# A change to a kernel

A Trainium2 kernel in raw Bass. Each change is traced through the code before it is run; then its result is given, and at the end why.

## The inputs

From the reference program:

~~~python
kernel_name = 'mk_conv_seq_d2_conv_nhwc128_r4_410a8e'
~~~

The reference program's inputs, by name, type and shape:

~~~text
x: float32 [1, 128, 128, 32]
L0_conv_ln1_w: float32 [32]
L0_conv_ln1_b: float32 [32]
L0_conv_left1: float32 [32, 32]
L0_conv_left2: float32 [32, 32]
L0_conv_right1: float32 [32, 32]
L0_conv_right2: float32 [32, 32]
L0_conv_ln2_w: float32 [32]
L0_conv_ln2_b: float32 [32]
L0_conv_out_w: float32 [32, 32]
L0_conv_gate: float32 [32, 32]
L1_conv_W_left: float32 [32, 32]
L1_conv_b_left: float32 [32]
L1_conv_W_right: float32 [32, 32]
L1_conv_b_right: float32 [32]
L1_conv_W_gate: float32 [32, 32]
L1_conv_b_gate: float32 [32]
L1_conv_W_eq: float32 [32, 32]
L1_conv_b_eq: float32 [32]
L1_conv_W_out: float32 [32, 32]
L1_conv_b_out: float32 [32]
L1_conv_ln_scale: float32 [32]
L1_conv_ln_bias: float32 [32]
~~~

## The kernel

This version passes the check below. Parts that the changes do not touch are left out, as marked.

~~~python
import concourse.bass as bass
from concourse import mybir
from contextlib import ExitStack
P = 128
CH = 32
GRP = P // CH
CHUNKS = 8
SPC = P // CHUNKS
COLS = SPC * CH
BLK = COLS // P
EPS = 1e-5
MATS = ["left1", "right1", "left2", "right2", "gate0", "out0", "wleft", "weq", "wgate", "wright", "wout"]
VECS = ["ln1_w", "ln1_b", "ln2_w", "ln2_b", "b_left", "b_eq", "b_right", "b_gate", "b_out"]
ROWS = ["ln_scale", "ln_bias"]
SUMS1 = [(0, 8), (8, 16), (16, 32), (32, 48), (48, 64), (64, 96), (96, 112), (112, 128)]
ROOTS1 = [(0, 8), (8, 16), (16, 32), (32, 48), (48, 64), (64, 96), (96, 128)]
TURNS = [(0, 8), (8, 16)] + [(16 * n, 16 * n + 16) for n in range(1, 8)]
OWN_CENTRE = 1
WARM_UP = 10
POOL_SQ = 6
FIRST2 = 3 * SPC
GATE0_BANK = [0, 1, 3, 4, 5, 6, 7, 3]
GATES_FIRST = 2
ROOTS3 = [(0, 2), (2, 4), (4, 6), (6, 7), (7, 8)]
ROOT3_AT = {5: 0, 7: 1, 9: 2}
SCALE_AT = {6: [0], 7: [1], 8: [2], 9: [3]}
BIAS_AT = {7: [0], 8: [1], 9: [2, 3]}
def place(tokens, lo, hi):
    rest = tokens.rearrange("p (m q) c -> p m q c", q=SPC // 2)
    if hi - lo < SPC:
        c, h = lo // SPC, lo % SPC // (SPC // 2)
        return rest[:, 2 * c:2 * c + 2, GRP * h:GRP * h + GRP]
    return rest[:, 2 * lo // SPC:2 * hi // SPC]
def arrived(b):
    lo, hi = SUMS1[b]
    return 32 * max(1, (hi - lo) // SPC)
def holding(ranges, s):
    return next(n for n, (lo, hi) in enumerate(ranges) if lo <= s < hi)
def pair_layers(nc, x, weights, rows, out):
    fp32, fp32r = mybir.dt.float32, mybir.dt.float32r
    ALU, ACT, AX = mybir.AluOpType, mybir.ActivationFunctionType, mybir.AxisListType
    x_tok_dram = x[0].rearrange("s r c -> r s c")
    out_tok_dram = out[0].rearrange("s r c -> r s c")
    n_w = weights.shape[1]
    with ExitStack() as ctx:
        def sb(name, shape, dt=fp32):
            return ctx.enter_context(nc.sbuf_tensor(name, shape, dt))
        def sem(name):
            return ctx.enter_context(nc.semaphore(name))
        w_rep = sb("w_rep", [P, n_w])
        row_rep = sb("row_rep", [P, len(ROWS), CH])
        mask = sb("mask", [P, GRP, CH])
        ident = sb("ident", [P, P])
        centre_blk = sb("centre_blk", [P, P])
# ... lines 55 to 57 left out
        out0_raw_blk = sb("out0_raw_blk", [P, P])
        out0_scaled = sb("out0_scaled", [P, CH])
        out0_blk = sb("out0_blk", [P, P])
        q_bias = sb("q_bias", [P, 1])
# ... lines 62 to 65 left out
        leq_bias = sb("leq_bias", [P, 1])
        gate1_bias = sb("gate1_bias", [P, 1])
# ... lines 68 to 71 left out
        right_bias = sb("right_bias", [P, 1])
# ... lines 73 to 75 left out
        x_tok = sb("x_tok", [P, P, CH])
        xc = sb("xc", [P, P, CH])
        sq = sb("sq", [P, P, CH])
# ... lines 79 to 85 left out
        acc_q = sb("acc_q", [P, 2, 4, P])
        gT = sb("gT", [P, CHUNKS, COLS])
        st = sb("st", [P, 3, P])
        sums1 = sb("sums1", [P, 4, P])
        std = sb("std", [P, 3, P])
        rstd = sb("rstd", [P, 3, P])
        eps = sb("eps", [P, 1])
# ... lines 93 to 105 left out
        bank = ctx.enter_context(nc.psum_tensor("bank", [P, 8, COLS], fp32))
        def vec(name):
            i = len(MATS) * CH + VECS.index(name)
            return w_rep[:, i:i + 1]
        def mat(name):
            i = MATS.index(name) * CH
            return w_rep[:, i:i + CH]
        x_in = [sem(f"x_in{b}") for b in range(len(SUMS1))]
        w_in, r_in, x_out = sem("w_in"), sem("r_in"), sem("x_out")
        zeroed, consts, blocks, centre_ready = sem("zeroed"), sem("consts"), sem("blocks"), sem("centre_ready")
        out0_scaled_ready, wprod, out0_ready = sem("out0_scaled_ready"), sem("wprod"), sem("out0_ready")
        wout_centred = sem("wout_centred")
        sum1, minus1, sumsq1, diff1 = sem("sum1"), sem("minus1"), sem("sumsq1"), sem("diff1")
        mean1, centred1_pool, squared1 = sem("mean1"), sem("centred1_pool"), sem("squared1")
        var1, root1, rstd1 = sem("var1"), sem("root1"), sem("rstd1")
        xn_ready, xn_pool = sem("xn_ready"), sem("xn_pool")
        lr_blk_ready, centre0 = sem("lr_blk_ready"), sem("centre0")
        step, eps_set, warm = sem("step"), sem("eps_set"), sem("warm")
        proj_split, x1_high_ready, x1_low_ready = sem("proj_split"), sem("x1_high_ready"), sem("x1_low_ready")
        bo_ps, biases = sem("bo_ps"), sem("biases")
# ... lines 126 to 142 left out
        TT, Q, XT, L, G, RS, Y = 0, 1, 2, 3, 4, 5, 6
        SCALED = Q
        def halves(cols, lo, hi):
            v = cols.rearrange("p (n h k) -> p n (h k)", n=2, h=2)
            if hi - lo == SPC:
                return v
            h = lo % SPC // (SPC // 2)
            return v[:, :, h * P:(h + 1) * P]
        def even_first(features):
            return features.rearrange("p e (q n) -> p n q e", n=2)
        def stat(row, lo, hi):
            return place(row.rearrange("p (s a) -> p s a", a=1), lo, hi)
        def each_feature(row, lo, hi):
            v = stat(row, lo, hi)
            return v.to_broadcast([P, v.shape[1], v.shape[2], CH])
        def in_order(bank_, j):
            n, h = divmod(j, 2)
            return bank_.rearrange("p (h g n c) -> p h n g c", h=2, g=GRP, n=2)[:, h, n]
        block = ctx.enter_context(nc.Block())
        @block.sync
        def _(sp):
            for b, (lo, hi) in enumerate(SUMS1):
                for first in range(lo, hi, SPC):
                    last = min(first + SPC, hi)
                    for n in range(2):
                        sp.dma_start(place(x_tok[:], first, last)[:, n], x_tok_dram[:, first + n:last:2, :]
                                     ).then_inc(x_in[b], 16)
            for c in range(CHUNKS - 1):
                s = slice(c * SPC, (c + 1) * SPC)
                sp.wait_ge(final, c + 1)
                sp.dma_start(out_tok_dram[:, s, :], sq[:, s, :]).then_inc(x_out, 16)
            s = slice(P - SPC // 2, P)
            sp.wait_ge(last_half, 2)
            sp.dma_start(out_tok_dram[:, s, :], sq[:, s, :]).then_inc(x_out, 16)
            sp.wait_ge(x_out, 16 * CHUNKS)
        @block.gpsimd
        def _(pool):
            nc.gpsimd.memset(mask[:], 0.0).then_inc(zeroed, 1)
            nc.gpsimd.memset(ident[:], 0.0).then_inc(zeroed, 1)
            nc.gpsimd.memset(pair_mask[:], 0.0).then_inc(zeroed, 1)
            pool.wait_ge(zeroed, 3)
            nc.gpsimd.affine_select(out=ident[:], in_=ident[:], compare_op=ALU.not_equal, fill=1.0,
                                    base=0, pattern=[[-1, P]], channel_multiplier=1).then_inc(consts, 1)
            for g in range(GRP):
                pool.wait_ge(consts, 1 + g)
                nc.gpsimd.memset(mask[g * CH:(g + 1) * CH, g, :], 1.0).then_inc(consts, 1)
            for g in range(GRP):
                pool.wait_ge(consts, 1 + GRP + g)
                nc.gpsimd.memset(pair_mask[g * CH:(g + 1) * CH, g % 2, :], 1.0).then_inc(consts, 1)
            def centre(b):
                lo, hi = SUMS1[b]
                pool.wait_ge(mean1, b + 1)
                nc.gpsimd.tensor_tensor(place(xc[:], lo, hi), place(x_tok[:], lo, hi),
                                        each_feature(sums1[:, 0], lo, hi),
                                        ALU.subtract).then_inc(centred1_pool, 1)
            def normalise1(n):
                lo, hi = TURNS[n]
                pool.wait_ge(rstd1, holding(ROOTS1, lo) + 1)
                pool.wait_ge(centred1_pool, holding(SUMS1, lo) + 1 - OWN_CENTRE)
                nc.gpsimd.tensor_tensor(place(xc[:], lo, hi), place(xc[:], lo, hi),
                                        each_feature(rstd[:, 0], lo, hi), ALU.mult).then_inc(xn_pool, 1)
            def block_diagonal(dst, src):
                nc.gpsimd.tensor_tensor(dst.rearrange("p (g c) -> p g c", g=GRP),
                                        src.rearrange("p (a c) -> p a c", a=1).to_broadcast([P, GRP, CH]),
                                        mask[:], ALU.mult).then_inc(blocks, 1)
            pool.wait_ge(consts, 1 + 2 * GRP)
            pool.wait_ge(w_in, 16)
            nc.gpsimd.tensor_scalar(out0_scaled[:], mat("out0"), vec("ln2_w"), None, ALU.mult
                                    ).then_inc(out0_scaled_ready, 1)
            block_diagonal(out0_raw_blk[:], mat("out0"))
            nc.gpsimd.tensor_tensor(lr_blk[:],
                                    w_rep[:, 0:4 * CH].rearrange("p (a m c) -> p a m c", a=1, m=4)
                                    .to_broadcast([P, 2, 4, CH]),
                                    pair_mask[:].rearrange("p g (a c) -> p g a c", a=1).to_broadcast([P, 2, 4, CH]),
                                    ALU.mult).then_inc(lr_blk_ready, 1)
            centre(1)
            for b in range(2, 6):
                centre(b)
                normalise1(b - 1)
            normalise1(5)
            normalise1(6)
            for b in (6, 7):
                centre(b)
            for n in (7, 8):
                normalise1(n)
            block_diagonal(gate0_blk[:], mat("gate0"))
            nc.gpsimd.tensor_tensor(leq[:], mat("wleft"), mat("weq"), ALU.add).then_inc(pool_step, 1)
            nc.gpsimd.tensor_tensor(leq_bias[:], vec("b_left"), vec("b_eq"), ALU.add).then_inc(pool_step, 1)
            pool.wait_ge(pool_step, 2)
            block_diagonal(leq_blk[:], leq[:])
            block_diagonal(gate1_blk[:], mat("wgate"))
            block_diagonal(right_blk[:], mat("wright"))
            pool.wait_ge(wout_centred, 1)
            block_diagonal(wout_blk[:], wout_c[:])
            pool.wait_ge(r_in, 16)
            pool.wait_ge(blocks, 6)
            for dst, blk in ((centre_scaled, centre_blk), (wout_scaled, wout_blk)):
                nc.gpsimd.tensor_tensor(dst[:].rearrange("p (g c) -> p g c", g=GRP),
                                        blk[:].rearrange("p (g c) -> p g c", g=GRP),
                                        row_rep[:, 0:1, :].to_broadcast([P, GRP, CH]),
                                        ALU.mult).then_inc(out_scaled, 1)
            for n, blk in enumerate((leq_blk, gate1_blk)):
                nc.gpsimd.tensor_copy(proj_high[:, n], blk[:]).then_inc(proj_split, 1)
            pool.wait_ge(proj_split, 2)
            for n, blk in enumerate((leq_blk, gate1_blk)):
                nc.gpsimd.tensor_tensor(proj_low[:, n], blk[:], proj_high[:, n],
                                        ALU.subtract).then_inc(proj_split, 1)
            for b in range(1, POOL_SQ):
                pool.wait_ge(psq_ready, b + 1)
# ... lines 252 to 256 left out
            def normalise2(c):
                s = slice(c * SPC, (c + 1) * SPC)
                pool.wait_ge(rstd2, 1 if c * SPC < FIRST2 else 2)
                if c >= 2:
                    pool.wait_ge(tT_ps, c - 1)
                nc.gpsimd.tensor_tensor(place(t_tok[:, c % 2], 0, SPC), even_first(p_sb[:, :, s]),
                                        even_first(rstd[:, 1:2, s]).to_broadcast([P, 2, SPC // 2, CH]),
                                        ALU.mult).then_inc(t_ready, 1)
            def low1(c):
                pool.wait_ge(x1_high_ready, c + 1)
                if c >= 2:
                    pool.wait_ge(l_ps, c - 1)
                nc.gpsimd.tensor_tensor(x1_low[:, c % 2], x1T[:, c % 3], x1_high[:, c % 2],
                                        ALU.subtract).then_inc(x1_low_ready, 1)
# ... lines 271 to 279 left out
            def bias3(c):
                s = slice(c * SPC, (c + 1) * SPC)
                pool.wait_ge(scaled, c + 1)
                nc.gpsimd.tensor_tensor(sq[:, s, :], yn[:, s, :], row_rep[:, 1:2, :].to_broadcast([P, SPC, CH]),
                                        ALU.add).then_inc(final, 1)
            normalise2(1)
            for i in range(CHUNKS + 2):
# ... lines 287 to 297 left out
                bias3(c)
        @block.scalar
        def _(act):
            act.dma_start(w_rep[:], weights.rearrange("(a p) n -> a p n", a=1).to_broadcast([GRP, CH, n_w])
                          ).then_inc(w_in, 16)
            act.dma_start(row_rep[:], rows.rearrange("(a v) c -> a v c", a=1).to_broadcast([P, len(ROWS), CH])
                          ).then_inc(r_in, 16)
            def square1(b):
                lo, hi = SUMS1[b]
                act.wait_ge(x_in[b], arrived(b))
                nc.scalar.activation(place(sq[:], lo, hi), place(x_tok[:], lo, hi), ACT.Square).then_inc(squared1, 1)
            def root(layer, lo, hi, done):
                values, of = std[:, layer, lo:hi], st[:, layer, lo:hi]
                if layer == 0:
                    values, of = stat(std[:, 0], lo, hi), stat(st[:, 0], lo, hi)
                nc.scalar.activation(values, of, ACT.Sqrt, scale=1.0 / CH, bias=eps[:]).then_inc(done, 1)
            def root1_of(b):
                lo, hi = ROOTS1[b]
                act.wait_ge(var1, holding(SUMS1, hi - 1) + 1)
                root(0, lo, hi, root1)
            def affine1(n):
                lo, hi = TURNS[n]
                c = lo // SPC
                act.wait_ge(xnT_ps, n + 1)
                nc.scalar.activation(halves(xnT[:, c], lo, hi), halves(bank[:, n % 2], lo, hi), ACT.Identity,
                                     bias=vec("ln1_b"), scale=vec("ln1_w")).then_inc(xnT_ready, 1)
            def sigmoid_lr(c, h):
                j = 2 * c + h
                act.wait_ge(lr_ps, j + 1)
                if j >= 3:
                    act.wait_ge(lr_ready, j - 2)
                lo = 2 + 2 * (j % 3)
                src = bank[:, lo:lo + 2].rearrange("p b (s f) -> p (b s) f", f=4 * CH)
                nc.scalar.activation(sig_lr[:, j % 3].rearrange("p (s f) -> p s f", f=2 * CH),
                                     src[:, :, 0:2 * CH], ACT.Sigmoid).then_inc(lr_sig, 1)
            act.wait_ge(eps_set, 1)
            nc.scalar.activation(std[:, 0, 0:1], eps[:], ACT.Sqrt).then_inc(warm, 1)
            act.wait_ge(warm, 1)
            square1(0)
            square1(1)
            root1_of(0)
            square1(2)
            act.wait_ge(w_in, 16)
            affine1(0)
            root1_of(1)
            square1(3)
            root1_of(2)
            square1(4)
            affine1(1)
            root1_of(3)
            square1(5)
            affine1(2)
            root1_of(4)
            square1(6)
            root1_of(5)
            for c in range(CHUNKS):
                sigmoid_lr(c, 0)
                if c == 0:
                    affine1(3)
                elif c < CHUNKS - 2:
                    affine1(c + 3)
                sigmoid_lr(c, 1)
                if c == 0:
                    square1(7)
                if c == 2:
                    root1_of(6)
            for b in range(8):
                act.wait_ge(tri_ps, b + 1)
                src = bank[:, b].rearrange("p (e s) -> p e s", e=4)
                nc.scalar.activation(p_sb[:, 4 * b:4 * b + 4, :], src, ACT.Copy).then_inc(p_ready, 1)
                nc.scalar.activation(p_sq[:, 4 * b:4 * b + 4, :], src, ACT.Square).then_inc(psq_ready, 1)
            def gate0(c):
                act.wait_ge(g_ps, c + 1)
                nc.scalar.activation(gT[:, c], bank[:, GATE0_BANK[c]], ACT.Sigmoid).then_inc(g_ready, 1)
            for c in range(GATES_FIRST):
                gate0(c)
            act.wait_ge(var2, 1)
            root(1, 0, FIRST2, root2)
            def evacuate_tT(c):
                act.wait_ge(tT_ps, c + 1)
                if c >= 2:
                    act.wait_ge(q_ps, c - 1)
                nc.scalar.activation(tT[:, c % 2], bank[:, TT], ACT.Copy).then_inc(tT_ready, 1)
            def high1(c):
                act.wait_ge(x1_ready, BLK * (c + 1))
                if c >= 2:
                    act.wait_ge(l_ps, c - 1)
                nc.scalar.activation(x1_high[:, c % 2], x1T[:, c % 3], ACT.Copy).then_inc(x1_high_ready, 1)
            def sums_of_right(m):
                act.wait_ge(rs_ps, m + 1)
                nc.scalar.activation(rsum[:, 2 * m:2 * m + 2].rearrange("p c b -> p (c b)"),
                                     bank[:, RS, 0:2 * BLK], ACT.Identity,
                                     bias=right_bias[:]).then_inc(rs_ready, 1)
            def gate1(c):
                act.wait_ge(g1_ps, c + 1)
                if c >= 2:
                    act.wait_ge(oa_ready, c - 1)
                nc.scalar.activation(sig1[:, c % 2], bank[:, G], ACT.Sigmoid, bias=gate1_bias[:]
                                     ).then_inc(sig1_ready, 1)
            def evacuate_y(c):
                s = slice(c * SPC, (c + 1) * SPC)
                src = bank[:, Y + c % 2].rearrange("p (s c) -> p s c", c=CH)
                act.wait_ge(y_ps, c + 1)
                nc.scalar.activation(sq[:, s, :], src, ACT.Square).then_inc(ysq_ready, 1)
                nc.scalar.activation(y[:, s, :], src, ACT.Copy).then_inc(y_ready, 1)
            def root3_of(b):
                act.wait_ge(var3, ROOTS3[b][1])
                root(2, ROOTS3[b][0] * SPC, ROOTS3[b][1] * SPC, root3)
# ... lines 406 to 431 left out
            s = slice(P - SPC, P - SPC // 2)
            act.wait_ge(last_half, 1)
            act.dma_start(out_tok_dram[:, s, :], sq[:, s, :]).then_inc(half_out, 16)
            act.wait_ge(half_out, 16)
        @block.vector
        def _(dve):
            steps = [0]
            def link(instruction):
                steps[0] += 1
                instruction.then_inc(step, 1)
                dve.wait_ge(step, steps[0])
            def add_x(b):
                lo, hi = SUMS1[b]
                dve.wait_ge(x_in[b], arrived(b))
                nc.vector.tensor_reduce(stat(sums1[:, 1], lo, hi), place(x_tok[:], lo, hi), AX.X, ALU.add
                                        ).then_inc(sum1, 1)
            def mean(b):
                lo, hi = SUMS1[b]
                sums = stat(sums1[:, 1], lo, hi)
                dve.wait_ge(sum1, b + 1)
                nc.vector.tensor_scalar(stat(sums1[:, 0], lo, hi), sums, 1.0 / CH, None, ALU.mult).then_inc(mean1, 1)
                nc.vector.scalar_tensor_tensor(out=stat(sums1[:, 2], lo, hi), in0=sums, scalar=-1.0 / CH, in1=sums,
                                               op0=ALU.mult, op1=ALU.mult).then_inc(minus1, 1)
            def add_squares(b):
                lo, hi = SUMS1[b]
                dve.wait_ge(squared1, b + 1)
                nc.vector.tensor_reduce(stat(sums1[:, 3], lo, hi), place(sq[:], lo, hi), AX.X, ALU.add
                                        ).then_inc(sumsq1, 1)
            def difference(first, last):
                lo, hi = SUMS1[first][0], SUMS1[last][1]
                dve.wait_ge(minus1, last + 1)
                dve.wait_ge(sumsq1, last + 1)
                nc.vector.tensor_tensor(stat(st[:, 0], lo, hi), stat(sums1[:, 3], lo, hi), stat(sums1[:, 2], lo, hi),
                                        ALU.add).then_inc(diff1, last + 1 - first)
            def variance1(first, last):
                lo, hi = SUMS1[first][0], SUMS1[last][1]
                dve.wait_ge(diff1, last + 1)
                nc.vector.tensor_scalar(stat(st[:, 0], lo, hi), stat(st[:, 0], lo, hi), 0.0, None,
                                        ALU.max).then_inc(var1, last + 1 - first)
            def inverse1(b):
                lo, hi = ROOTS1[b]
                dve.wait_ge(root1, b + 1)
                nc.vector.reciprocal(stat(rstd[:, 0], lo, hi), stat(std[:, 0], lo, hi)).then_inc(rstd1, 1)
            def multiply_lr(c, h):
                j = 2 * c + h
                s = slice(c * SPC + h * SPC // 2, c * SPC + (h + 1) * SPC // 2)
                lo = 2 + 2 * (j % 3)
                src = bank[:, lo:lo + 2].rearrange("p b (s f) -> p (b s) f", f=4 * CH)
                dve.wait_ge(lr_sig, j + 1)
                nc.vector.tensor_tensor(lr[:, :, s].rearrange("p f s -> p s f"), src[:, :, 2 * CH:4 * CH],
                                        sig_lr[:, j % 3].rearrange("p (s f) -> p s f", f=2 * CH),
                                        ALU.mult).then_inc(lr_ready, 1)
            nc.vector.memset(eps[:], EPS).then_inc(eps_set, 1)
            dve.wait_ge(consts, 5)
            nc.vector.scalar_tensor_tensor(out=centre_blk[:], in0=mask[:].rearrange("p g c -> p (g c)"),
                                           scalar=-1.0 / CH, in1=ident[:], op0=ALU.mult,
                                           op1=ALU.add).then_inc(centre_ready, 1)
            add_x(0)
            mean(0)
            add_squares(0)
            difference(0, 0)
            variance1(0, 0)
            lo, hi = SUMS1[0]
            dve.wait_ge(mean1, 1)
            nc.vector.tensor_tensor(place(xc[:], lo, hi), place(x_tok[:], lo, hi),
                                    each_feature(sums1[:, 0], lo, hi), ALU.subtract).then_inc(centre0, 1)
            add_x(1)
            inverse1(0)
            mean(1)
            dve.wait_ge(centre0, 1)
            dve.wait_ge(rstd1, 1)
            nc.vector.tensor_tensor(place(xc[:], lo, hi), place(xc[:], lo, hi),
                                    each_feature(rstd[:, 0], lo, hi), ALU.mult).then_inc(xn_ready, 1)
            add_squares(1)
            add_x(2)
            difference(1, 1)
            mean(2)
            variance1(1, 1)
            add_squares(2)
            inverse1(1)
            difference(2, 2)
            dve.wait_ge(wprod, 1)
            nc.vector.tensor_tensor(out0_blk[:].rearrange("p (g c) -> p g c", g=GRP),
                                    bank[:, 7, 0:CH].rearrange("p (a c) -> p a c", a=1).to_broadcast([P, GRP, CH]),
                                    mask[:], ALU.mult).then_inc(out0_ready, 1)
            variance1(2, 2)
            nc.vector.tensor_copy(q_bias[:], bank[:, 7, CH:CH + 1]).then_inc(out0_ready, 1)
            add_x(3)
            inverse1(2)
            mean(3)
            add_squares(3)
            add_x(4)
            difference(3, 3)
            mean(4)
            variance1(3, 3)
            add_squares(4)
            inverse1(3)
            difference(4, 4)
            add_x(5)
            variance1(4, 4)
            mean(5)
            add_squares(5)
            inverse1(4)
            difference(5, 5)
            variance1(5, 5)
            inverse1(5)
            for c in range(CHUNKS):
                multiply_lr(c, 0)
                if c == 1:
                    add_x(6)
                    add_x(7)
                    mean(6)
                    mean(7)
                multiply_lr(c, 1)
                if c == 1:
                    add_squares(6)
                    add_squares(7)
                    difference(6, 7)
                    variance1(6, 7)
                if c == 2:
                    inverse1(6)
                    dve.wait_ge(w_in, 16)
                    link(nc.vector.tensor_reduce(wout_mean[:], mat("wout"), AX.X, ALU.add))
                    link(nc.vector.tensor_scalar(wout_mean[:], wout_mean[:], 1.0 / CH, None, ALU.mult))
                    nc.vector.tensor_scalar(wout_c[:], mat("wout"), wout_mean[:], None, ALU.subtract
                                            ).then_inc(wout_centred, 1)
            dve.wait_ge(bo_ps, 1)
            dve.wait_ge(blocks, 5)
            nc.vector.tensor_tensor(leq_bias[:], leq_bias[:], bank[:, 1, 0:1], ALU.subtract).then_inc(biases, 1)
            nc.vector.tensor_tensor(gate1_bias[:], vec("b_gate"), bank[:, 1, 1:2], ALU.subtract).then_inc(biases, 1)
            link(nc.vector.tensor_tensor(right_bias[:], vec("b_right"), bank[:, 1, 2:3], ALU.subtract))
            nc.vector.tensor_scalar(right_bias[:], right_bias[:], float(P), None, ALU.mult).then_inc(biases, 1)
            def tick(instruction):
                steps[0] += 1
                instruction.then_inc(step, 1)
                return steps[0]
# ... lines 568 to 574 left out
            def add_last_p(s):
                nc.vector.tensor_tensor(acc_p[:, :, s], bank[:, 7].rearrange("p (e s) -> p e s", e=4)[:, :, s],
                                        acc_p[:, :, s], ALU.add).then_inc(p_added, 1)
            def variance2(s, added):
                q = tick(nc.vector.tensor_tensor(acc_q[:, 1, :, s], p_sq[:, 24:28, s], p_sq[:, 28:32, s], ALU.add))
# ... lines 580 to 620 left out
                    nc.vector.scalar_tensor_tensor(out=x1T[:, c % 3, b], in0=bank[:, XT, b], scalar=vec("b_out"),
                                                   in1=u[:, c % 2, b], op0=ALU.add, op1=ALU.add,
                                                   accum_out=x1_sum[:, c, j:j + 1]).then_inc(x1_ready, 1)
            def gated1(c):
                dve.wait_ge(l_ps, c + 1)
                dve.wait_ge(sig1_ready, c + 1)
                if c >= 2:
                    dve.wait_ge(oT_ready, c - 1)
                nc.vector.scalar_tensor_tensor(out=o_a[:, c % 2], in0=bank[:, L], scalar=leq_bias[:],
                                               in1=sig1[:, c % 2], op0=ALU.add, op1=ALU.mult).then_inc(oa_ready, 1)
            def variance3(c):
                s = slice(c * SPC, (c + 1) * SPC)
                dve.wait_ge(ysq_ready, c + 1)
                nc.vector.tensor_reduce(st[:, 2, s], sq[:, s, :], AX.X, ALU.add).then_inc(var3, 1)
            def inverse3(b):
                lo, hi = ROOTS3[b][0] * SPC, ROOTS3[b][1] * SPC
                dve.wait_ge(root3, b + 1)
                nc.vector.reciprocal(rstd[:, 2, lo:hi], std[:, 2, lo:hi]).then_inc(rstd3, 1)
# ... lines 639 to 647 left out
            def normalise3(c, lo, hi):
                dve.wait_ge(ys_ps, c - CHUNKS + 3)
                src = bank[:, SCALED + c % 2].rearrange("p (s c) -> p s c", c=CH)[:, lo - c * SPC:hi - c * SPC, :]
                nc.vector.tensor_tensor(yn[:, lo:hi, :], src,
                                        rstd[:, 2:3, lo:hi].rearrange("p a s -> p s a").to_broadcast([P, hi - lo, CH]),
                                        ALU.mult).then_inc(scaled, 1)
# ... lines 654 to 690 left out
        def _(pe):
            def transpose_xn(n):
                lo, hi = TURNS[n]
                if n < OWN_CENTRE:
                    pe.wait_ge(xn_ready, n + 1)
                else:
                    pe.wait_ge(xn_pool, n + 1 - OWN_CENTRE)
                if n >= 2:
                    pe.wait_ge(xnT_ready, n - 1)
                c = lo // SPC
                for j in range(BLK) if hi - lo == SPC else range(lo % SPC // (SPC // 2), BLK, 2):
                    s = c * SPC + j * GRP
                    last = nc.tensor.transpose(bank[:, n % 2, j * P:(j + 1) * P],
                                               xc[:, s:s + GRP, :].rearrange("p s c -> p (s c)"), ident[:])
                last.then_inc(xnT_ps, 1)
            def project_lr(c, h):
                j = 2 * c + h
                pe.wait_ge(xnT_ready, holding(TURNS, 8 * j) + 1)
                if j >= 3:
                    pe.wait_ge(lr_ready, j - 2)
                for n in range(2):
                    if j == 1 and n == 1:
                        transpose_xn(2)
                    k = 2 * n + h
                    for t in range(2):
                        half = slice(t * P // 2, (t + 1) * P // 2)
                        dst = bank[:, 2 + 2 * (j % 3) + t].rearrange("p (g n f) -> p n g f", g=2, n=2)[:, n]
                        last = nc.tensor.matmul(dst, xnT[half, c, k * P:(k + 1) * P],
                                                lr_blk[half].rearrange("p g m c -> p g (m c)"),
                                                start=True, stop=True, skip_group_check=True)
                last.then_inc(lr_ps, 1)
            pe.wait_ge(consts, 5)
            for _ in range(WARM_UP):
                nc.tensor.matmul(bank[:, 6, 0:P], ident[:], ident[:], start=True, stop=True)
            pe.wait_ge(centre_ready, 1)
            pe.wait_ge(out0_scaled_ready, 1)
            nc.tensor.matmul(bank[:, 7, 0:CH], centre_blk[:], out0_scaled[:], start=True, stop=True)
            pe.wait_ge(blocks, 1)
            nc.tensor.matmul(bank[:, 7, CH:CH + 1], out0_raw_blk[:], vec("ln2_b"), start=True, stop=True
                             ).then_inc(wprod, 1)
            transpose_xn(0)
            pe.wait_ge(lr_blk_ready, 1)
            for c in range(CHUNKS):
                if c == 1:
                    pe.wait_ge(out0_ready, 2)
                project_lr(c, 0)
                if c == 0:
                    transpose_xn(1)
                elif c < CHUNKS - 2:
                    transpose_xn(c + 3)
                project_lr(c, 1)
                if c == 0:
                    transpose_xn(3)
            pe.wait_ge(blocks, 6)
            pe.wait_ge(xnT_ready, len(TURNS))
            for n, blk in enumerate((leq_blk, gate1_blk, right_blk)):
                last = nc.tensor.matmul(bank[:, 1, n:n + 1], blk[:], vec("b_out"), start=True, stop=True)
            last.then_inc(bo_ps, 1)
            pe.wait_ge(lr_ready, 2 * CHUNKS)
            for e in range(CH):
                if e == 4:
                    pe.wait_ge(biases, 3)
                last = nc.tensor.matmul(bank[:, e // 4, (e % 4) * P:(e % 4 + 1) * P], lr[:, e, :], lr[:, CH + e, :],
                                        start=True, stop=True)
                if e % 4 == 3:
                    last.then_inc(tri_ps, 1)
            def project_gate0(c):
                b = GATE0_BANK[c]
                pe.wait_ge(psq_ready, b + 1)
                if b:
                    pe.wait_ge(p_added, b if b < 7 else 8)
                if b in GATE0_BANK[:c]:
                    pe.wait_ge(g_ready, GATE0_BANK.index(b) + 1)
                nc.tensor.matmul(bank[:, b], gate0_blk[:], xnT[:, c], start=True, stop=True).then_inc(g_ps, 1)
            def transpose_x(c):
                if c:
# ... lines 767 to 769 left out
                for j in range(BLK):
                    s = c * SPC + j * GRP
                    last = nc.tensor.transpose(bank[:, XT, j * P:(j + 1) * P],
                                               x_tok[:, s:s + GRP, :].rearrange("p s c -> p (s c)"), ident[:])
                last.then_inc(xT_ps, 1)
            for c in range(6):
                project_gate0(c)
# ... lines 777 to 789 left out
            def project_q(c):
                pe.wait_ge(tT_ready, c + 1)
                if c:
                    pe.wait_ge(x1_ready, BLK * (c - 1) + 1)
                else:
                    pe.wait_ge(g_ready, Q + 1)
                nc.tensor.matmul(bank[:, Q], out0_blk[:], tT[:, c % 2], start=True, stop=True).then_inc(q_ps, 1)
                if c:
                    transpose_x(c)
            def project_sums(m):
                pe.wait_ge(x1_ready, 2 * BLK * (m + 1))
                pe.wait_ge(rs_ready, m) if m else pe.wait_ge(g_ready, GATE0_BANK.index(RS) + 1)
                nc.tensor.matmul(bank[:, RS, 0:2 * BLK], right_blk[:],
                                 x1_sum[:, 2 * m:2 * m + 2].rearrange("p c b -> p (c b)"), start=True, stop=True
                                 ).then_inc(rs_ps, 1)
            def project_split(c, b, n, done):
                nc.tensor.matmul(bank[:, b], proj_high[:, n], x1_high[:, c % 2], start=True, stop=False)
                nc.tensor.matmul(bank[:, b], proj_low[:, n], x1_high[:, c % 2], start=False, stop=False)
                pe.wait_ge(x1_low_ready, c + 1)
                nc.tensor.matmul(bank[:, b], proj_high[:, n], x1_low[:, c % 2], start=False, stop=True
                                 ).then_inc(done, 1)
# ... lines 811 to 832 left out
            def project_y(c):
                b = Y + c % 2
                pe.wait_ge(oT_ready, c + 1)
                for j in range(BLK):
                    k = slice(j * P, (j + 1) * P)
                    last = nc.tensor.matmul(in_order(bank[:, b], j), oT[:, c % 2, k], wout_blk[:], start=False,
                                            stop=j == BLK - 1, skip_group_check=True)
                last.then_inc(y_ps, 1)
# ... lines 841 to 869 left out
def kernel(**inputs):
# ... lines 871 to 886 left out
    args = [nc.dram_tensor(n, v.shape, _mybir.dt.from_np(v.dtype), kind="ExternalInput").ap()
            for n, v in arrays.items()]
    args.append(nc.dram_tensor("out", a["x"].shape, _mybir.dt.float32, kind="ExternalOutput").ap())
# ... lines 890 to 893 left out
~~~

## The check

Each version is built for the chip and then run in the instruction-level simulator with its race detector on. The run must end, and the outputs must be finite and agree with the reference within bounds. A version can fail by a data race, a semaphore race, a deadlock, NaN or inf, wrong values, a read of memory that it has not written, or a refusal by the build. The simulator fills memory that was never written with NaN and refuses most reads of bytes that still belong to an earlier tile. The race detector takes semaphore waits and drains, with what follows from them, as order. Queue order serves between TensorE's matmuls and transposes, except in the row-tile case below; on another engine it does not order a compute instruction's write after an earlier compute instruction's read, whatever the distance. It also counts as data races, when nothing orders them, two engines on one PSUM bank and 32-partition quadrant, reads included; two matmuls from different row tiles of one tiling mode into one bank and quadrant; and two Pool instructions in which different Q7 cores both read or both write the same 16 partitions, the cores being counted from each operand's start partition. A wait on an engine's compute instruction covers its earlier compute instructions. Most reads of SBUF or PSUM bytes last written under another tensor's name are refused, padding included.

## Change 1, to the kernel above

~~~diff
--- before.py
+++ after.py
@@ -12,7 +12,7 @@
 MATS = ["left1", "right1", "left2", "right2", "gate0", "out0", "wleft", "weq", "wgate", "wright", "wout"]
 VECS = ["ln1_w", "ln1_b", "ln2_w", "ln2_b", "b_left", "b_eq", "b_right", "b_gate", "b_out"]
 ROWS = ["ln_scale", "ln_bias"]
-SUMS1 = [(0, 8), (8, 16), (16, 32), (32, 48), (48, 64), (64, 96), (96, 112), (112, 128)]
+SUMS1 = [(0, 8), (8, 16)] + [(16 * n, 16 * n + 16) for n in range(1, 8)]
 ROOTS1 = [(0, 8), (8, 16), (16, 32), (32, 48), (48, 64), (64, 96), (96, 128)]
 TURNS = [(0, 8), (8, 16)] + [(16 * n, 16 * n + 16) for n in range(1, 8)]
 OWN_CENTRE = 1
@@ -86,7 +86,7 @@
         acc_q = sb("acc_q", [P, 2, 4, P])
         gT = sb("gT", [P, CHUNKS, COLS])
         st = sb("st", [P, 3, P])
-        sums1 = sb("sums1", [P, 4, P])
+        stats1 = sb("stats1", [P, P, 3])
         std = sb("std", [P, 3, P])
         rstd = sb("rstd", [P, 3, P])
         eps = sb("eps", [P, 1])
@@ -113,11 +113,10 @@
         x_in = [sem(f"x_in{b}") for b in range(len(SUMS1))]
         w_in, r_in, x_out = sem("w_in"), sem("r_in"), sem("x_out")
         zeroed, consts, blocks, centre_ready = sem("zeroed"), sem("consts"), sem("blocks"), sem("centre_ready")
-        out0_scaled_ready, wprod, out0_ready = sem("out0_scaled_ready"), sem("wprod"), sem("out0_ready")
+        out0_scaled_ready, out0_ready = sem("out0_scaled_ready"), sem("out0_ready")
         wout_centred = sem("wout_centred")
-        sum1, minus1, sumsq1, diff1 = sem("sum1"), sem("minus1"), sem("sumsq1"), sem("diff1")
-        mean1, centred1_pool, squared1 = sem("mean1"), sem("centred1_pool"), sem("squared1")
-        var1, root1, rstd1 = sem("var1"), sem("root1"), sem("rstd1")
+        stats1_ready, centred1_pool = sem("stats1_ready"), sem("centred1_pool")
+        root1, rstd1 = sem("root1"), sem("rstd1")
         xn_ready, xn_pool = sem("xn_ready"), sem("xn_pool")
         lr_blk_ready, centre0 = sem("lr_blk_ready"), sem("centre0")
         step, eps_set, warm = sem("step"), sem("eps_set"), sem("warm")
@@ -152,6 +151,9 @@
             return features.rearrange("p e (q n) -> p n q e", n=2)
         def stat(row, lo, hi):
             return place(row.rearrange("p (s a) -> p s a", a=1), lo, hi)
+        def mean_of(lo, hi):
+            v = place(stats1[:, :, 1:2], lo, hi)
+            return v.to_broadcast([P, v.shape[1], v.shape[2], CH])
         def each_feature(row, lo, hi):
             v = stat(row, lo, hi)
             return v.to_broadcast([P, v.shape[1], v.shape[2], CH])
@@ -164,7 +166,7 @@
             for b, (lo, hi) in enumerate(SUMS1):
                 for first in range(lo, hi, SPC):
                     last = min(first + SPC, hi)
-                    for n in range(2):
+                    for n in range(2 if b else 1):
                         sp.dma_start(place(x_tok[:], first, last)[:, n], x_tok_dram[:, first + n:last:2, :]
                                      ).then_inc(x_in[b], 16)
             for c in range(CHUNKS - 1):
@@ -191,9 +193,8 @@
                 nc.gpsimd.memset(pair_mask[g * CH:(g + 1) * CH, g % 2, :], 1.0).then_inc(consts, 1)
             def centre(b):
                 lo, hi = SUMS1[b]
-                pool.wait_ge(mean1, b + 1)
-                nc.gpsimd.tensor_tensor(place(xc[:], lo, hi), place(x_tok[:], lo, hi),
-                                        each_feature(sums1[:, 0], lo, hi),
+                pool.wait_ge(stats1_ready, b + 1)
+                nc.gpsimd.tensor_tensor(place(xc[:], lo, hi), place(x_tok[:], lo, hi), mean_of(lo, hi),
                                         ALU.subtract).then_inc(centred1_pool, 1)
             def normalise1(n):
                 lo, hi = TURNS[n]
@@ -207,24 +208,28 @@
                                         mask[:], ALU.mult).then_inc(blocks, 1)
             pool.wait_ge(consts, 1 + 2 * GRP)
             pool.wait_ge(w_in, 16)
-            nc.gpsimd.tensor_scalar(out0_scaled[:], mat("out0"), vec("ln2_w"), None, ALU.mult
-                                    ).then_inc(out0_scaled_ready, 1)
-            block_diagonal(out0_raw_blk[:], mat("out0"))
             nc.gpsimd.tensor_tensor(lr_blk[:],
                                     w_rep[:, 0:4 * CH].rearrange("p (a m c) -> p a m c", a=1, m=4)
                                     .to_broadcast([P, 2, 4, CH]),
                                     pair_mask[:].rearrange("p g (a c) -> p g a c", a=1).to_broadcast([P, 2, 4, CH]),
                                     ALU.mult).then_inc(lr_blk_ready, 1)
             centre(1)
-            for b in range(2, 6):
+            normalise1(1)
+            centre(2)
+            normalise1(2)
+            centre(3)
+            normalise1(3)
+            for b in (4, 5, 6):
                 centre(b)
-                normalise1(b - 1)
-            normalise1(5)
-            normalise1(6)
-            for b in (6, 7):
-                centre(b)
+            for n in (4, 5, 6):
+                normalise1(n)
+                if n < 6:
+                    centre(n + 3)
             for n in (7, 8):
                 normalise1(n)
+            nc.gpsimd.tensor_scalar(out0_scaled[:], mat("out0"), vec("ln2_w"), None, ALU.mult
+                                    ).then_inc(out0_scaled_ready, 1)
+            block_diagonal(out0_raw_blk[:], mat("out0"))
             block_diagonal(gate0_blk[:], mat("gate0"))
             nc.gpsimd.tensor_tensor(leq[:], mat("wleft"), mat("weq"), ALU.add).then_inc(pool_step, 1)
             nc.gpsimd.tensor_tensor(leq_bias[:], vec("b_left"), vec("b_eq"), ALU.add).then_inc(pool_step, 1)
@@ -298,22 +303,20 @@
                 bias3(c)
         @block.scalar
         def _(act):
+            lo, hi = SUMS1[0]
+            act.dma_start(place(x_tok[:], lo, hi)[:, 1], x_tok_dram[:, lo + 1:hi:2, :]).then_inc(x_in[0], 16)
             act.dma_start(w_rep[:], weights.rearrange("(a p) n -> a p n", a=1).to_broadcast([GRP, CH, n_w])
                           ).then_inc(w_in, 16)
             act.dma_start(row_rep[:], rows.rearrange("(a v) c -> a v c", a=1).to_broadcast([P, len(ROWS), CH])
                           ).then_inc(r_in, 16)
-            def square1(b):
-                lo, hi = SUMS1[b]
-                act.wait_ge(x_in[b], arrived(b))
-                nc.scalar.activation(place(sq[:], lo, hi), place(x_tok[:], lo, hi), ACT.Square).then_inc(squared1, 1)
             def root(layer, lo, hi, done):
                 values, of = std[:, layer, lo:hi], st[:, layer, lo:hi]
                 if layer == 0:
-                    values, of = stat(std[:, 0], lo, hi), stat(st[:, 0], lo, hi)
+                    values, of = stat(std[:, 0], lo, hi), place(stats1[:, :, 2:3], lo, hi)
                 nc.scalar.activation(values, of, ACT.Sqrt, scale=1.0 / CH, bias=eps[:]).then_inc(done, 1)
             def root1_of(b):
                 lo, hi = ROOTS1[b]
-                act.wait_ge(var1, holding(SUMS1, hi - 1) + 1)
+                act.wait_ge(stats1_ready, holding(SUMS1, hi - 1) + 1)
                 root(0, lo, hi, root1)
             def affine1(n):
                 lo, hi = TURNS[n]
@@ -333,34 +336,29 @@
             act.wait_ge(eps_set, 1)
             nc.scalar.activation(std[:, 0, 0:1], eps[:], ACT.Sqrt).then_inc(warm, 1)
             act.wait_ge(warm, 1)
-            square1(0)
-            square1(1)
             root1_of(0)
-            square1(2)
+            root1_of(1)
             act.wait_ge(w_in, 16)
             affine1(0)
-            root1_of(1)
-            square1(3)
             root1_of(2)
-            square1(4)
             affine1(1)
             root1_of(3)
-            square1(5)
+            sigmoid_lr(0, 0)
             affine1(2)
-            root1_of(4)
-            square1(6)
-            root1_of(5)
-            for c in range(CHUNKS):
+            sigmoid_lr(0, 1)
+            affine1(3)
+            sigmoid_lr(1, 0)
+            sigmoid_lr(1, 1)
+            sigmoid_lr(2, 0)
+            for b in (4, 5, 6):
+                root1_of(b)
+            affine1(4)
+            sigmoid_lr(2, 1)
+            for c in range(3, CHUNKS):
+                if c < CHUNKS - 1:
+                    affine1(c + 2)
                 sigmoid_lr(c, 0)
-                if c == 0:
-                    affine1(3)
-                elif c < CHUNKS - 2:
-                    affine1(c + 3)
                 sigmoid_lr(c, 1)
-                if c == 0:
-                    square1(7)
-                if c == 2:
-                    root1_of(6)
             for b in range(8):
                 act.wait_ge(tri_ps, b + 1)
                 src = bank[:, b].rearrange("p (e s) -> p e s", e=4)
@@ -440,34 +438,16 @@
                 steps[0] += 1
                 instruction.then_inc(step, 1)
                 dve.wait_ge(step, steps[0])
-            def add_x(b):
+            def statistics1(b):
                 lo, hi = SUMS1[b]
                 dve.wait_ge(x_in[b], arrived(b))
-                nc.vector.tensor_reduce(stat(sums1[:, 1], lo, hi), place(x_tok[:], lo, hi), AX.X, ALU.add
-                                        ).then_inc(sum1, 1)
-            def mean(b):
-                lo, hi = SUMS1[b]
-                sums = stat(sums1[:, 1], lo, hi)
-                dve.wait_ge(sum1, b + 1)
-                nc.vector.tensor_scalar(stat(sums1[:, 0], lo, hi), sums, 1.0 / CH, None, ALU.mult).then_inc(mean1, 1)
-                nc.vector.scalar_tensor_tensor(out=stat(sums1[:, 2], lo, hi), in0=sums, scalar=-1.0 / CH, in1=sums,
-                                               op0=ALU.mult, op1=ALU.mult).then_inc(minus1, 1)
-            def add_squares(b):
-                lo, hi = SUMS1[b]
-                dve.wait_ge(squared1, b + 1)
-                nc.vector.tensor_reduce(stat(sums1[:, 3], lo, hi), place(sq[:], lo, hi), AX.X, ALU.add
-                                        ).then_inc(sumsq1, 1)
-            def difference(first, last):
-                lo, hi = SUMS1[first][0], SUMS1[last][1]
-                dve.wait_ge(minus1, last + 1)
-                dve.wait_ge(sumsq1, last + 1)
-                nc.vector.tensor_tensor(stat(st[:, 0], lo, hi), stat(sums1[:, 3], lo, hi), stat(sums1[:, 2], lo, hi),
-                                        ALU.add).then_inc(diff1, last + 1 - first)
-            def variance1(first, last):
-                lo, hi = SUMS1[first][0], SUMS1[last][1]
-                dve.wait_ge(diff1, last + 1)
-                nc.vector.tensor_scalar(stat(st[:, 0], lo, hi), stat(st[:, 0], lo, hi), 0.0, None,
-                                        ALU.max).then_inc(var1, last + 1 - first)
+                c, half = lo // SPC * SPC, hi - lo < SPC
+                first = lo % SPC // (SPC // 2) * GRP
+                places = [c + 8 * n + first + k for n in range(2) for k in (0, 2)] if half else range(lo, hi, 2)
+                for k in places:
+                    last = nc.vector.bn_stats(stats1[:, k:k + 2, :].rearrange("p s v -> p (s v)"),
+                                              x_tok[:, k:k + 2, :].rearrange("p s c -> p c s"))
+                last.then_inc(stats1_ready, 1)
             def inverse1(b):
                 lo, hi = ROOTS1[b]
                 dve.wait_ge(root1, b + 1)
@@ -486,80 +466,52 @@
             nc.vector.scalar_tensor_tensor(out=centre_blk[:], in0=mask[:].rearrange("p g c -> p (g c)"),
                                            scalar=-1.0 / CH, in1=ident[:], op0=ALU.mult,
                                            op1=ALU.add).then_inc(centre_ready, 1)
-            add_x(0)
-            mean(0)
-            add_squares(0)
-            difference(0, 0)
-            variance1(0, 0)
+            statistics1(0)
             lo, hi = SUMS1[0]
-            dve.wait_ge(mean1, 1)
-            nc.vector.tensor_tensor(place(xc[:], lo, hi), place(x_tok[:], lo, hi),
-                                    each_feature(sums1[:, 0], lo, hi), ALU.subtract).then_inc(centre0, 1)
-            add_x(1)
+            dve.wait_ge(stats1_ready, 1)
+            nc.vector.tensor_tensor(place(xc[:], lo, hi), place(x_tok[:], lo, hi), mean_of(lo, hi), ALU.subtract
+                                    ).then_inc(centre0, 1)
             inverse1(0)
-            mean(1)
             dve.wait_ge(centre0, 1)
             dve.wait_ge(rstd1, 1)
             nc.vector.tensor_tensor(place(xc[:], lo, hi), place(xc[:], lo, hi),
                                     each_feature(rstd[:, 0], lo, hi), ALU.mult).then_inc(xn_ready, 1)
-            add_squares(1)
-            add_x(2)
-            difference(1, 1)
-            mean(2)
-            variance1(1, 1)
-            add_squares(2)
+            statistics1(1)
             inverse1(1)
-            difference(2, 2)
-            dve.wait_ge(wprod, 1)
-            nc.vector.tensor_tensor(out0_blk[:].rearrange("p (g c) -> p g c", g=GRP),
-                                    bank[:, 7, 0:CH].rearrange("p (a c) -> p a c", a=1).to_broadcast([P, GRP, CH]),
-                                    mask[:], ALU.mult).then_inc(out0_ready, 1)
-            variance1(2, 2)
-            nc.vector.tensor_copy(q_bias[:], bank[:, 7, CH:CH + 1]).then_inc(out0_ready, 1)
-            add_x(3)
+            statistics1(2)
             inverse1(2)
-            mean(3)
-            add_squares(3)
-            add_x(4)
-            difference(3, 3)
-            mean(4)
-            variance1(3, 3)
-            add_squares(4)
+            statistics1(3)
             inverse1(3)
-            difference(4, 4)
-            add_x(5)
-            variance1(4, 4)
-            mean(5)
-            add_squares(5)
+            statistics1(4)
+            multiply_lr(0, 0)
+            multiply_lr(0, 1)
+            statistics1(5)
+            multiply_lr(1, 0)
+            statistics1(6)
+            statistics1(7)
             inverse1(4)
-            difference(5, 5)
-            variance1(5, 5)
             inverse1(5)
-            for c in range(CHUNKS):
-                multiply_lr(c, 0)
-                if c == 1:
-                    add_x(6)
-                    add_x(7)
-                    mean(6)
-                    mean(7)
-                multiply_lr(c, 1)
-                if c == 1:
-                    add_squares(6)
-                    add_squares(7)
-                    difference(6, 7)
-                    variance1(6, 7)
+            statistics1(8)
+            inverse1(6)
+            multiply_lr(1, 1)
+            for c in range(2, CHUNKS):
+                for h in range(2):
+                    multiply_lr(c, h)
                 if c == 2:
-                    inverse1(6)
                     dve.wait_ge(w_in, 16)
                     link(nc.vector.tensor_reduce(wout_mean[:], mat("wout"), AX.X, ALU.add))
                     link(nc.vector.tensor_scalar(wout_mean[:], wout_mean[:], 1.0 / CH, None, ALU.mult))
                     nc.vector.tensor_scalar(wout_c[:], mat("wout"), wout_mean[:], None, ALU.subtract
                                             ).then_inc(wout_centred, 1)
             dve.wait_ge(bo_ps, 1)
+            nc.vector.tensor_tensor(out0_blk[:].rearrange("p (g c) -> p g c", g=GRP),
+                                    bank[:, 1, 0:CH].rearrange("p (a c) -> p a c", a=1).to_broadcast([P, GRP, CH]),
+                                    mask[:], ALU.mult).then_inc(out0_ready, 1)
+            nc.vector.tensor_copy(q_bias[:], bank[:, 1, CH:CH + 1]).then_inc(out0_ready, 1)
             dve.wait_ge(blocks, 5)
-            nc.vector.tensor_tensor(leq_bias[:], leq_bias[:], bank[:, 1, 0:1], ALU.subtract).then_inc(biases, 1)
-            nc.vector.tensor_tensor(gate1_bias[:], vec("b_gate"), bank[:, 1, 1:2], ALU.subtract).then_inc(biases, 1)
-            link(nc.vector.tensor_tensor(right_bias[:], vec("b_right"), bank[:, 1, 2:3], ALU.subtract))
+            nc.vector.tensor_tensor(leq_bias[:], leq_bias[:], bank[:, 1, CH + 1:CH + 2], ALU.subtract).then_inc(biases, 1)
+            nc.vector.tensor_tensor(gate1_bias[:], vec("b_gate"), bank[:, 1, CH + 2:CH + 3], ALU.subtract).then_inc(biases, 1)
+            link(nc.vector.tensor_tensor(right_bias[:], vec("b_right"), bank[:, 1, CH + 3:CH + 4], ALU.subtract))
             nc.vector.tensor_scalar(right_bias[:], right_bias[:], float(P), None, ALU.mult).then_inc(biases, 1)
             def tick(instruction):
                 steps[0] += 1
@@ -709,8 +661,6 @@
                 if j >= 3:
                     pe.wait_ge(lr_ready, j - 2)
                 for n in range(2):
-                    if j == 1 and n == 1:
-                        transpose_xn(2)
                     k = 2 * n + h
                     for t in range(2):
                         half = slice(t * P // 2, (t + 1) * P // 2)
@@ -723,33 +673,36 @@
             for _ in range(WARM_UP):
                 nc.tensor.matmul(bank[:, 6, 0:P], ident[:], ident[:], start=True, stop=True)
             pe.wait_ge(centre_ready, 1)
-            pe.wait_ge(out0_scaled_ready, 1)
-            nc.tensor.matmul(bank[:, 7, 0:CH], centre_blk[:], out0_scaled[:], start=True, stop=True)
-            pe.wait_ge(blocks, 1)
-            nc.tensor.matmul(bank[:, 7, CH:CH + 1], out0_raw_blk[:], vec("ln2_b"), start=True, stop=True
-                             ).then_inc(wprod, 1)
             transpose_xn(0)
             pe.wait_ge(lr_blk_ready, 1)
-            for c in range(CHUNKS):
-                if c == 1:
-                    pe.wait_ge(out0_ready, 2)
+            project_lr(0, 0)
+            transpose_xn(1)
+            project_lr(0, 1)
+            transpose_xn(2)
+            transpose_xn(3)
+            project_lr(1, 0)
+            project_lr(1, 1)
+            project_lr(2, 0)
+            transpose_xn(4)
+            project_lr(2, 1)
+            for c in range(3, CHUNKS):
+                if c < CHUNKS - 1:
+                    transpose_xn(c + 2)
                 project_lr(c, 0)
-                if c == 0:
-                    transpose_xn(1)
-                elif c < CHUNKS - 2:
-                    transpose_xn(c + 3)
                 project_lr(c, 1)
-                if c == 0:
-                    transpose_xn(3)
+            pe.wait_ge(out0_scaled_ready, 1)
             pe.wait_ge(blocks, 6)
             pe.wait_ge(xnT_ready, len(TURNS))
+            nc.tensor.matmul(bank[:, 1, 0:CH], centre_blk[:], out0_scaled[:], start=True, stop=True)
+            nc.tensor.matmul(bank[:, 1, CH:CH + 1], out0_raw_blk[:], vec("ln2_b"), start=True, stop=True)
             for n, blk in enumerate((leq_blk, gate1_blk, right_blk)):
-                last = nc.tensor.matmul(bank[:, 1, n:n + 1], blk[:], vec("b_out"), start=True, stop=True)
+                last = nc.tensor.matmul(bank[:, 1, CH + 1 + n:CH + 2 + n], blk[:], vec("b_out"), start=True, stop=True)
             last.then_inc(bo_ps, 1)
             pe.wait_ge(lr_ready, 2 * CHUNKS)
             for e in range(CH):
                 if e == 4:
                     pe.wait_ge(biases, 3)
+                    pe.wait_ge(out0_ready, 2)
                 last = nc.tensor.matmul(bank[:, e // 4, (e % 4) * P:(e % 4 + 1) * P], lr[:, e, :], lr[:, CH + e, :],
                                         start=True, stop=True)
                 if e % 4 == 3:
~~~

### Trace

1. The hunks, in order.
- SUMS1 now has 9 batches, equal to TURNS; x_in gets 9 semaphores.
- sums1 is replaced by stats1 [P, P, 3].
- wprod, sum1, minus1, sumsq1, diff1, mean1, squared1 and var1 go; stats1_ready is added.
- mean_of reads field 1 of stats1.
- SP issues only n = 0 of batch 0; ACT issues n = 1 on x_in[0].
- Pool: centre waits on stats1_ready, centre and normalise1 are reordered, out0_scaled and out0_raw_blk come later.
- ACT: square1 goes, root reads field 2 of stats1, and the order is new.
- DVE: statistics1 uses bn_stats, the order is new, out0_blk and q_bias read bank 1, bias columns shift by CH + 1.
- PE: new order, out0 matmuls move to bank 1, `out0_ready >= 2` is added at e == 4.

2. Arrival counts. arrived(0) = 32, met by one SP and one ACT DMA at 16 each; the wait is for the full sum. Batches 1 to 8 have two SP DMAs each, and `(hi - lo) // SPC` is at most 1, so 32 again. The counts agree.

3. Does bn_stats cover the slots? For b = 0, c = 0, first = 0, places = 0, 2, 8, 10, so slots 0-3 and 8-11. place(0, 8) gives m = 0, 1 and q = 0..3, the same slots. For b = 1, first = 4, slots 4-7 and 12-15, matching h = 1. For b = 8, range(112, 128, 2). Each call writes 6 values for two slots, from an input "p c s" that alternates the slots. Fields 1 and 2 are used as mean and as sum of squared deviations, scaled by 1/CH. The Trainium skill does not say what bn_stats writes or which patterns it accepts, so this stays open. Every read of stats1 follows a stats1_ready wait on DVE's last call of the batch.

4. Root waits. holding(SUMS1, hi - 1) + 1 for ROOTS1 gives 1, 2, 3, 4, 5, 7, 9. The std[:, 0, 0:1] warm write precedes `act.wait_ge(warm, 1)`. normalise1(n) waits rstd1 of 2, 3, 4, 5, 6, 6, 7, 7 for n = 1..8 and centred1_pool >= n. Pool's centre calls run 1, 2, 3, 4, 5, 6, then 7 after normalise1(4) and 8 after normalise1(5), so count n means batch n.

5. Is there a cycle early on? DVE inverse1(1) needs root1_of(1), second on ACT and needing only statistics1(1). ACT affine1(0) needs transpose 0, which needs xn_ready from DVE. affine1(1) needs transpose 1, after project_lr(0,0), which needs affine1(0) and lr_blk; Pool's normalise1(1) needs inverse1(1). root1_of(3) needs statistics1(3), which follows inverse1(2) and root1_of(2). multiply_lr(0,1) needs sigmoid j = 1, after affine1(2), transpose 2, normalise1(2). All resolve.

6. The middle. project_lr(1,1), j = 3, needs lr_ready >= 1. multiply_lr(1,0) needs sigmoid j = 2, after affine1(3), transpose 3, normalise1(3), inverse1(3), which is already issued. sigmoid j = 4 needs lr_ready >= 2 and project_lr(2,0), which waits holding(TURNS, 32) + 1 = 4 affines. ACT then runs root1_of(4), (5) and (6); DVE runs inverse1(4), inverse1(5), statistics1(8), inverse1(6). root1_of(6) needs stats 9, and statistics1(8) waits only for root1 >= 6 through inverse1(5), given by root1_of(5). affine1(4) needs transpose 4 and normalise1(4), with rstd1 >= 5. project_lr(2,1), j = 5, needs lr_ready >= 3, given by multiply_lr(1,0). No cycle forms here.

7. The loop from c = 3. transpose 5 waits xnT_ready >= 4 and normalise1(5). project_lr(3,0), j = 6, needs holding(TURNS, 48) + 1 = 5 affines and lr_ready >= 4, from multiply_lr(1,1). The last transpose is c = 6, n = 8; affine1(8) matches it, and j = 14 needs 9 affines. wout_centred comes after multiply_lr(2,1), which needs nothing from Pool's later work. Every wait is reached.

8. Banks 0 and 1. Transpose n waits `xnT_ready >= n - 1`, the affine of n - 2 on the same bank. The new bank 1 matmuls follow `pe.wait_ge(xnT_ready, len(TURNS))`, so ACT is finished there. They write columns 0:32, 32 and 33-35, each with start and stop; the Trainium skill, PSUM — Partial Sum Buffer, states that first_mm clears bits and leaves data, so earlier columns survive. DVE reads after `bo_ps >= 1`. The e == 4 matmul overwrites bank 1 after biases >= 3 and out0_ready >= 2. The blocks count is still out0_raw, gate0, leq, gate1, right, wout, so 5 and 6 keep their meaning; out0_scaled has its own wait. Readers of out0_blk and q_bias come after those waits or later on DVE through step links.

9. Banks 2 to 7. Pair j % 3 is reused only after `lr_ready >= j - 2`. ACT's sigmoid j and DVE's multiply j are ordered by lr_sig. The warm-up matmuls write bank 6 from the full array; j = 2 writes banks 6 and 7 from row tiles, bank 6 from rows 0-63. Is there semaphore order? project_lr(1,0) waits xnT_ready >= 3, an affine that waited on xnT_ps of a later PE transpose, and that wait covers the earlier warm-ups. Each bank always takes the same row tile t. The removed `out0_ready` wait at c == 1 guarded bank 7, which no longer holds out0 data.

10. Removed waits. With square1 gone, ACT no longer waits on x_in, and it reads no x_tok in the printed lines. Pool's centre reads x_tok after stats1_ready, whose batch waited on x_in[b]. transpose_x follows all nine affines, hence all arrivals. sq loses its early use. st[:, 0] is no longer written, and no printed line reads it. variance2, residual0 and scale3 are partly left out, so no use of sums1 or st[:, 0] there can be checked. On ACT, Sqrt and Sigmoid alternate; the Trainium skill, ScalarE: Activation LUTs, says the back end inserts table loads, which costs only time.

11. Forecast. No cycle, unordered access or unwritten read follows from the printed lines. The open point is bn_stats: a refusal of its strided input, or another field layout giving wrong values. The riskiest ordered access is the e == 4 overwrite of bank 1 under DVE's new reads, closed by `pe.wait_ge(out0_ready, 2)` together with `pe.wait_ge(biases, 3)`. The version is expected to pass.

Verdict before the run: it passes the check (chance of passing: 70 in 100).

### Result

The version passed the check. It also gave the right result on a Trainium2 chip.

## Why change 1 passed

A near version failed with a data race:

~~~text
PsumBankConflict: PSUM bank conflict (core 0): DVE READ(bank) and the earlier PE WRITE(bank) both use PSUM bank 1, partitions 0-31, and nothing orders them: the earlier instruction is PE instruction #111 and engine DVE is only synchronized with PE instructions through #108.
Prior Instruction I-1064 :  PE Matmult out=[dt.float32@bank_set+547:[[4096, 128], [1, 1]]] in=[dt.float32@w_rep_set+360:[[361, 128], [1, 1]], dt.float32@right_blk_set:[[128, 128], [1, 128]]] start_tensor_calc=True stop_tensor_calc=True tile_size=(128, 128) tile_position=(0, 0)  update:S[bo_ps]++1
[cut]
~~~

From that version to this one:

~~~diff
--- before.py
+++ after.py
@@ -114,5 +114,5 @@
         w_in, r_in, x_out = sem("w_in"), sem("r_in"), sem("x_out")
         zeroed, consts, blocks, centre_ready = sem("zeroed"), sem("consts"), sem("blocks"), sem("centre_ready")
-        out0_scaled_ready, wprod, out0_ready = sem("out0_scaled_ready"), sem("wprod"), sem("out0_ready")
+        out0_scaled_ready, out0_ready = sem("out0_scaled_ready"), sem("out0_ready")
         wout_centred = sem("wout_centred")
         stats1_ready, centred1_pool = sem("stats1_ready"), sem("centred1_pool")
@@ -504,10 +504,9 @@
                     nc.vector.tensor_scalar(wout_c[:], mat("wout"), wout_mean[:], None, ALU.subtract
                                             ).then_inc(wout_centred, 1)
-            dve.wait_ge(wprod, 1)
+            dve.wait_ge(bo_ps, 1)
             nc.vector.tensor_tensor(out0_blk[:].rearrange("p (g c) -> p g c", g=GRP),
                                     bank[:, 1, 0:CH].rearrange("p (a c) -> p a c", a=1).to_broadcast([P, GRP, CH]),
                                     mask[:], ALU.mult).then_inc(out0_ready, 1)
             nc.vector.tensor_copy(q_bias[:], bank[:, 1, CH:CH + 1]).then_inc(out0_ready, 1)
-            dve.wait_ge(bo_ps, 1)
             dve.wait_ge(blocks, 5)
             nc.vector.tensor_tensor(leq_bias[:], leq_bias[:], bank[:, 1, CH + 1:CH + 2], ALU.subtract).then_inc(biases, 1)
@@ -696,6 +695,5 @@
             pe.wait_ge(xnT_ready, len(TURNS))
             nc.tensor.matmul(bank[:, 1, 0:CH], centre_blk[:], out0_scaled[:], start=True, stop=True)
-            nc.tensor.matmul(bank[:, 1, CH:CH + 1], out0_raw_blk[:], vec("ln2_b"), start=True, stop=True
-                             ).then_inc(wprod, 1)
+            nc.tensor.matmul(bank[:, 1, CH:CH + 1], out0_raw_blk[:], vec("ln2_b"), start=True, stop=True)
             for n, blk in enumerate((leq_blk, gate1_blk, right_blk)):
                 last = nc.tensor.matmul(bank[:, 1, CH + 1 + n:CH + 2 + n], blk[:], vec("b_out"), start=True, stop=True)
~~~

The tightest place is PSUM bank 1. The change packs five TensorE results into it: columns 0:32, column 32, and columns 33 to 35. The deciding rule comes from the Trainium skill, PSUM — Partial Sum Buffer, and the message applies it: two engines may not access one bank and quadrant at once, even at disjoint columns.

The line that keeps this right is `dve.wait_ge(bo_ps, 1)`, placed ahead of the `out0_blk` and `q_bias` reads. `bo_ps` is incremented by the fifth matmul, and that wait covers the four before it.

The near version waited on `wprod`, incremented by the second matmul, and reached `bo_ps` only after those two reads. Three `b_out` matmuls were left unordered, which fits the gap from #108 to #111. I-1064 is the `right_blk` matmul: offset 547 is 512 + 35, bank 1, column `CH + 3`. The message does not name the DVE read; it is likely the `out0_blk` multiply of `bank[:, 1, 0:CH]`.

The kernel before the change also waited on `wprod`. There the products sat in bank 7 and the bias matmuls in bank 1, so the two did not share a bank. The near version on a chip: not run.

The trace in hindsight. Step 8 decided it: "DVE reads after `bo_ps >= 1`". It gave this one line and did not say that the wait must cover the whole bank. Step 11 ranked the `e == 4` overwrite as riskier, while the near version broke at these reads.

Step 6 says statistics1(8) "waits only for root1 >= 6"; it also waits `x_in[8] >= 32`, which SP's DMAs meet.

The simulator and chip results settle step 3's doubt: `bn_stats` accepts the strided input, and fields 1 and 2 serve as used. Step 8's claim about readers of `q_bias` rested on left-out lines; step 10 left uses of `sums1` and `st[:, 0]` in such lines unchecked, and the pass clears both.

To carry over. When a change moves several matmul results into one PSUM bank, check that the first reader on another engine waits on the last matmul of that run into the bank, not only on the one that wrote its own columns.
